# A change to a kernel

A Trainium2 kernel in raw Bass. Each change is traced through the code before it is run; then its result is given, and at the end why.

## The inputs

From the reference program:

~~~python
kernel_name = 'mk_vit_tower_postln_d1_tok_img256_r4_4946d8'
~~~

The reference program's inputs, by name, type and shape:

~~~text
x: float32 [32, 64, 64, 1]
L0_tok_p_w: float32 [3, 32]
L0_tok_p_b: float32 [32]
L0_tok_fw1: float32 [4, 32, 32, 12, 12, 2]
L0_tok_fw2: float32 [4, 32, 32, 12, 12, 2]
L0_tok_w_w: float32 [4, 32, 32]
L0_tok_w_b: float32 [4, 32]
L0_tok_bn_g: float32 [4, 32]
L0_tok_bn_b: float32 [4, 32]
L0_tok_q_w: float32 [32, 1]
L0_tok_q_b: float32 [1]
L0_attn_Wq: float32 [4, 64, 64]
L0_attn_Wk: float32 [4, 64, 64]
L0_attn_Wv: float32 [4, 64, 64]
L0_attn_Wo: float32 [4, 64, 64]
L0_attn_bo: float32 [4, 64]
L0_attn_ln1_g: float32 [4, 64]
L0_attn_ln1_b: float32 [4, 64]
L0_attn_W1: float32 [4, 64, 256]
L0_attn_b1: float32 [4, 256]
L0_attn_W2: float32 [4, 256, 64]
L0_attn_b2: float32 [4, 64]
L0_attn_ln2_g: float32 [4, 64]
L0_attn_ln2_b: float32 [4, 64]
L0_ffn_sW1: float32 [64, 64]
L0_ffn_sb1: float32 [64]
L0_ffn_sW2: float32 [64, 128]
L0_ffn_sb2: float32 [128]
L0_ffn_sW3: float32 [128, 64]
L0_ffn_sb3: float32 [64]
L0_ffn_eW1: float32 [4, 64, 128]
L0_ffn_eb1: float32 [4, 128]
L0_ffn_eW2: float32 [4, 128, 64]
L0_ffn_eb2: float32 [4, 64]
L0_ffn_eW3: float32 [4, 64, 64]
L0_ffn_eb3: float32 [4, 64]
L0_ffn_gW: float32 [64, 4]
L0_ffn_gb: float32 [4]
~~~

## The kernel

This version passes the check below. Parts that the changes do not touch are left out, as marked.

~~~python
import itertools
import numpy as np
import concourse.bass as bass
from concourse import mybir
from contextlib import ExitStack
LAYERS = 4
BATCH = 32
S = 64
CH = 32
MODES = 12
Q = 32
P = 128
# ... lines 13 to 17 left out
GRID_X, GRID_Y, GRID_ALL = 0, 128, 256
L_X, L_Y, L_PIXELS, L_SPECTRA, L_WEIGHTS, L_TURNED, L_ALL = 0, 128, 256, 512, 560, 608, 736
# ... lines 20 to 23 left out
def constants():
# ... lines 25 to 32 left out
    fwd_y = np.tile(both_y.reshape(2, Q, Q).transpose(1, 0, 2).reshape(Q, 2 * Q), (4, 1))
# ... lines 34 to 36 left out
    freq = np.stack([np.arange(MODES), S - np.concatenate([[MODES], np.arange(1, MODES)])])
    fwd_x = np.zeros((2, 2, 2, 2, 4, 8, 2, 2, Q))
    for layout in range(2):
        for xh in range(2):
            for i in range(4):
                for k in range(8):
                    angle = two_pi * x_of(layout, i, 8 * xh + k) * freq
# ... lines 44 to 50 left out
    for layout in range(2):
        x = np.array([x_of(layout, i, 4 * j + r) for i in range(4) for r in range(4) for j in range(4)])
        angle = two_pi * freq[:, :, None] * x
# ... lines 54 to 70 left out
    table = np.concatenate([
        fwd_y, front_y.reshape(P, 2 * Q),
        fwd_x.reshape(4, P, P).transpose(1, 0, 2).reshape(P, 4 * P),
        inv_x.reshape(2, P, P).transpose(1, 0, 2).reshape(P, 2 * P), inv_y.reshape(P, P), average, first, pick, sign], axis=1).astype(np.float32)
    line = np.linspace(0.0, 1.0, S, dtype=np.float32)
    grid = np.zeros((P, GRID_ALL), np.float32)
    grid[1, GRID_X:GRID_X + S] = line[[x_of(0, i, 4 * j + r) for i in range(4) for r in range(4) for j in range(4)]]
    grid[3, GRID_X:GRID_X + S] = 1.0
    grid[2, GRID_X + S:GRID_X + 2 * S] = 1.0
    with_grid = inv_y.copy()
    for t in range(4):
        with_grid[t, 0, MODES // 2, 0, t % 2] = 1.0
        with_grid[t, 0, MODES // 2, 1, t % 2] = line
    grid[:, GRID_Y:GRID_Y + P] = with_grid.reshape(P, P)
    lines = line.astype(np.float64)
    wave_x = np.exp(-1j * two_pi * np.outer(freq.reshape(2 * MODES), y)).reshape(2, MODES, S)
    wave_y = np.exp(-1j * two_pi * np.outer(ky, y))
    one = np.ones(S)
    grid_spec = np.zeros((2, 2, MODES, 2, 3, MODES))
    for f, (fx, fy) in enumerate(((lines, one), (one, lines), (one, one))):
        both = np.einsum("jk,m->jkm", wave_x @ fx, wave_y @ fy)
        for b in range(2):
            grid_spec[:, 0, :, b, f] = both.real
# ... lines 94 to 100 stand in the diff
    kh, i, k = np.meshgrid(np.arange(2), np.arange(4), np.arange(8), indexing="ij")
    x = (16 * i + 8 * kh + k).ravel()
    angle = two_pi * np.outer(freq.ravel(), x)
    for b in range(2):
        out[64 * b:64 * b + 2 * MODES, L_X + S * b:L_X + S * (b + 1)] = np.cos(angle)
        out[64 * b + Q:64 * b + Q + 2 * MODES, L_X + S * b:L_X + S * (b + 1)] = -np.sin(angle)
    for ky in range(MODES):
        pair, par = ky // 2, ky % 2
        wave = two_pi * ky * np.arange(S)
        weight = (1.0 if ky == 0 else 2.0) / (S * S)
        row = Q * (pair % 4) + 4 * (pair // 4) + 2 * par
        out[row, L_Y:L_Y + 2 * S] = weight * np.concatenate([np.cos(wave), np.sin(wave)])
        out[row + 1, L_Y:L_Y + 2 * S] = weight * np.concatenate([-np.sin(wave), np.cos(wave)])
    pixels = np.zeros((4, CH, 8, 4, 8))
    for q in range(4):
        for r in range(8):
            pixels[q, :, r, q, r] = 1.0
    out[:, L_PIXELS:L_PIXELS + 256] = pixels.reshape(P, 256)
    spectra = np.zeros((4, CH, MODES // 2, 2, 4))
    for pair in range(MODES // 2):
        for part in range(4):
            spectra[part, :, pair, pair // 4, part] = 1.0
    out[:, L_SPECTRA:L_SPECTRA + 48] = spectra.reshape(P, 48)
    weights = np.zeros((2, 2, CH, C_ALL))
    modes = 4.0 / (BATCH * float(S) ** 4)
    weights[:, :, :, C_CROSS:C_CROSS + 6] = 4.0 * modes
    weights[:, :, :, C_ENERGY:C_ENERGY + 6] = 2.0 * modes
    weights[0, :, :, C_CROSS] = 2.0 * modes
    weights[0, :, :, C_ENERGY] = 0.5 * modes
    weights[0, 0, :, C_PAIRS], weights[0, 1, :, C_PAIRS] = modes, -modes
    weights[0, 0, :, C_SELF], weights[0, 1, :, C_SELF] = 0.5 * modes, -0.5 * modes
    weights[:, :, :, C_SQUARES:C_SQUARES + 32] = 4.0 / (BATCH * S * S)
    weights[0, 0, :, C_MEAN:C_MEAN + 2] = 4.0 / (BATCH * S * S)
    out[:, L_WEIGHTS:L_WEIGHTS + C_ALL] = weights.reshape(P, C_ALL)
    return out.astype(np.float32)
def tower_layout(x, p_w, p_b, fw1, fw2, w_w, w_b, bn_g, bn_b, q_w, q_b):
    image = x.reshape(BATCH, S, S)
    where = np.array([[x_of(0, i, k) for k in range(16)] for i in range(4)])
    pixels = image[:, where, :].transpose(1, 2, 0, 3).reshape(4, 16 * BATCH * S)
    halves = image.reshape(PAIRS, 2, S, S)[:, :, where.reshape(4, 2, 8), :]
    turned = halves.transpose(1, 5, 3, 0, 2, 4).reshape(P, 2 * PAIRS * Q)
    lift = np.zeros((4, CH, 4, Q), np.float32)
    lift[0, :, :, 0:3] = p_w.T[:, None, :]
    lift[0, :, :, 3] = p_b[:, None]
    conv = np.tile(w_w.transpose(1, 0, 2).reshape(CH, LAYERS * CH), (4, 1))
    params = np.concatenate([w_b.T, bn_g.T, bn_b.T, q_w, np.broadcast_to(q_b, (CH, 1))], axis=1)
    order = np.concatenate([[0], np.arange(MODES - 1, 0, -1)])
    parts = np.stack([fw1, fw2[:, :, :, order]]).transpose(1, 5, 0, 2, 4, 6, 3)
    modes = np.stack([parts, parts[..., ::-1, :]], axis=3).reshape(LAYERS * MODES, P, 2 * MODES * CH)
    turned_back = np.zeros((P, 4 * CH), np.float32)
    turned_back[0:CH] = np.tile(w_w[LAYERS - 1].T, (1, 4))
# ... lines 152 to 157 stand in the diff
    ACT = mybir.ActivationFunctionType
    L = LAYERS
    RING = 4
    KW = MODES * 2 * CH
    KYP = MODES // 2
    OCT = 4
    QUADS = 8
    UNITS = 4 * OCT
    FU = PAIRS // 2
    BLK = 16 * 2 * S
    with ExitStack() as ctx:
        def sb(name, shape):
# ... lines 170 to 178 stand in the diff
        lift_w = sb("lift_w", [P, 4 * CH])
        lift_col = sb("lift_col", [P, 4])
        grid_t = sb("grid_t", [P, GRID_ALL])
        m_pixels = sb("m_pixels", [P, 8 * Q])
        m_spectra = sb("m_spectra", [P, 48])
        stats = sb("stats", [P, 4 * UNITS, 6])
        small = sb("small", [P, 24])
        ps = ctx.enter_context(nc.psum_tensor("ps", [P, 4096], f32))
        fwd_y = tab[:, T_FWD_Y:T_FWD_Y + 2 * Q]
        front_y = tab[:, T_FRONT_Y:T_FRONT_Y + 2 * Q]
        fwd_x = [[tab[:, T_FWD_X + P * (2 * a + r):T_FWD_X + P * (2 * a + r + 1)] for r in range(2)] for a in range(2)]
        inv_x = [tab[:, T_INV_X + P * a:T_INV_X + P * (a + 1)] for a in range(2)]
        inv_y = tab[:, T_INV_Y:T_INV_Y + P]
        sign = tab[:, T_SIGN:T_SIGN + 1]
        average = tab[:, T_AVERAGE:T_AVERAGE + P]
        first = tab[:, T_FIRST:T_FIRST + P]
        lift = wts[:, W_LIFT:W_LIFT + P]
        conv_w = [wts[:, W_CONV + CH * l:W_CONV + CH * (l + 1)] for l in range(L)]
        w_bias, bn_gain, bn_bias = ([wts[:, W_PARAMS + L * k + l:W_PARAMS + L * k + l + 1] for l in range(L)] for k in range(3))
        q_gain, q_bias = (wts[:, W_PARAMS + 3 * L + i:W_PARAMS + 3 * L + i + 1] for i in range(2))
        Vk = V[:, :].rearrange("p (k n) -> p k n", k=16)
        Vm = V[:, :].rearrange("p (m r n) -> p m r n", m=4, r=4)
        T = [A[:, BLK * i:BLK * (i + 1)] for i in range(3)]
        Y = A[:, 6144:8192]
        G = [A[:, 2048 * i:2048 * (i + 1)] for i in range(4)]
        T3 = A[:, 0:6144].rearrange("p (s k b h c) -> p b h s k c", s=3, k=16, b=2, h=2)
        W = [(r_ky[:, KW * k:KW * (k + 1)] if k < RING else A[:, KW * (k - RING):KW * (k - RING + 1)])
             .rearrange("p (k n) -> p k n", n=2 * CH) for k in range(MODES)]
        l_turned, room = A[:, 6144:7168], A[:, 7168:8192]
        l_spec, l_fixed, l_grid = room[:, 0:192], room[:, 192:576], room[:, 576:576 + 3 * MODES]
        l_waves, l_yt = MZ[:, 4096:4096 + 3 * MODES * CH], MZ[:, 5632:6144]
        grid_x, grid_y = grid_t[:, GRID_X:GRID_X + P], grid_t[:, GRID_Y:GRID_Y + P]
        last_t = r_ky[:, 0:L_ALL]
# ... lines 212 to 218 stand in the diff
        def squares_in(u):
            return range(early + 3 * u, early + 3 * u + 3)
        late = 2 * PAIRS - KYP
        def half_of_x(quad):
            return 4 * (quad % 2) if quad < 2 else 4 * (1 - quad % 2)
        def half_of_u(q, r):
            return 4 * (r % 2) if q == OCT - 1 else 4 * (r // 2)
        s_const = sem("s_const")
        s_feat = [sem(f"s_feat{q}") for q in range(OCT)]
        s_grid = sem("s_grid")
        s_zero = sem("s_zero")
        s_lift = sem("s_lift")
        s_lyt = sem("s_lyt")
        s_lspec = sem("s_lspec")
        s_min = sem("s_min")
        s_relu = sem("s_relu")
        s_T = sem("s_T")
        s_fy = sem("s_fy")
        s_Y = sem("s_Y")
        s_fx = sem("s_fx")
# ... lines 239 to 241 left out
        s_mix = sem("s_mix")
# ... lines 243 to 258 left out
        s_last = sem("s_last")
# ... lines 260 to 271 left out
        s_ua = sem("s_ua")
        s_uv = sem("s_uv")
        s_out = sem("s_out")
# ... lines 275 to 277 left out
        block = ctx.enter_context(nc.Block())
        @block.sync
        def _(sp):
            sp.dma_start(l_turned, turned).then_inc(s_const, 16)
            sp.dma_start(tab[:, :], table).then_inc(s_const, 16)
            sp.dma_start(wts[:, :], weights[:, 0:W_TURNED]).then_inc(s_const, 16)
            sp.dma_start(l_grid, grid_spectra).then_inc(s_const, 16)
            sp.dma_start(lift_col[:, :], lift_rows).then_inc(s_const, 16)
            def load_modes(l, ky):
                sp.dma_start(W[ky].rearrange("p k n -> p (k n)"), modes[l * MODES + ky]).then_inc(s_rload[ky], 16)
            def load_pixels(q):
                sp.dma_start(Vk[0:P:Q, :, 512 * q:512 * (q + 1)],
                             pixels.rearrange("p (k n) -> p k n", k=16)[:, :, 512 * q:512 * (q + 1)]).then_inc(s_feat[q], 16)
            for ky in range(MODES):
                load_modes(0, ky)
            sp.dma_start(grid_t[:, :], grid[:, 0:GRID_ALL]).then_inc(s_grid, 16)
            for q in range(OCT):
                load_pixels(q)
            for l in range(1, L):
                for ky in range(RING):
                    sp.wait_ge(s_mix, KYP * (l - 1) + ky // 2 + 1)
                    load_modes(l, ky)
                sp.wait_ge(s_fy, FU * l)
# ... lines 301 to 313 stand in the diff
                pool.wait_ge(s_rload[ky], 16 * (l + 1))
                nc.gpsimd.tensor_scalar(W[ky][:, :, 0:CH], W[ky][:, :, 0:CH], sign, 0.0, ALU.mult, ALU.add).then_inc(s_rky, 1)
            pool.wait_ge(s_const, 80)
            for l in range(L):
                for ky in range(MODES):
                    negate(l, ky)
        @block.scalar
        def _(act):
            act.wait_ge(s_lift, 3)
            nc.scalar.copy(l_spec, bank(1)[:, 0:MODES * PAIRS]).then_inc(s_lspec, 1)
            scale, bias = small[:, 0:1], small[:, 1:2]
            for l in range(L):
                def relu(n):
                    pair = Vk[:, :, P * n:P * (n + 1)]
                    nc.scalar.activation(pair, pair, ACT.Relu, bias=bias, scale=scale).then_inc(s_relu, 1)
                def square(m):
                    act.wait_ge(s_conv, m + 1)
                    nc.scalar.activation(bank(6, 2), bank(6, 2), ACT.Square,
                                         accum_out=tally[:, C_SQUARES + m:C_SQUARES + m + 1]).then_inc(s_square, 1)
                def energy(k):
# ... lines 334 to 339 left out
                if 0 < l < L - 1:
                    for n in range(PAIRS):
                        relu(n)
                if l == L - 1:
# ... lines 344 to 349 left out
                    for u in range(FU):
                        for i, m in enumerate(squares_in(u)):
# ... lines 352 to 354 left out
                    for k in range(KYP):
# ... lines 356 to 360 left out
                    nc.scalar.copy(z_one[:, 0:384], bank(0)[:, 0:384]).then_inc(s_onea, 1)
                    act.wait_ge(s_oney, 1)
                    nc.scalar.copy(g_one[:, 0:512], bank(2)).then_inc(s_ga, 1)
                    act.wait_ge(s_pbias, 1)
                    act.wait_ge(s_u0, 1)
                    nc.scalar.activation(u_out[:, 0:512], bank(4), ACT.Identity, bias=small[:, 14:15], scale=1.0).then_inc(s_ua, 1)
# ... lines 367 to 377 left out
        def _(dve):
# ... lines 379 to 406 left out
            for l in range(L):
# ... lines 408 to 417 left out
                def spectra_x(u):
                    dve.wait_ge(s_fx, PAIRS * (l - 1) + 2 * u + 2)
                    src = bank(4 + (2 * (u % 2) if l < L - 1 else 0), 2).rearrange("p (i n) -> p i n", i=2)[:, :, 0:MODES * CH]
# ... lines 421 to 439 left out
                if l == L - 1:
# ... lines 441 to 444 left out
                    for k in range(KYP):
                        dve.wait_ge(s_mix, KYP * l + k + 1)
                        kept = MZ[:, 1024 * k:1024 * k + 768]
                        nc.vector.tensor_copy(kept.rearrange("p (h n) -> p h n", h=2),
                                              bank(2 * (k % 2), 2).rearrange("p (h n) -> p h n", h=2)[:, :, 0:384]).then_inc(s_kept, 1)
                        dve.wait_ge(s_kept, k + 1)
                        if k:
                            dve.wait_ge(s_Z, KYP * l + k + 1)
                        nc.vector.scalar_tensor_tensor(out=spent[0].rearrange("p (h n) -> p h n", h=2),
                                                       in0=bank(4, 2).rearrange("p (h n) -> p h n", h=2)[:, :, 0:384], scalar=1.0,
                                                       in1=kept.rearrange("p (h n) -> p h n", h=2), op0=ALU.mult, op1=ALU.mult,
                                                       accum_out=tally[:, C_CROSS + k:C_CROSS + k + 1]).then_inc(s_Z, 1)
                        if k == 0:
                            dve.wait_ge(s_Z, KYP * l + 1)
# ... lines 459 to 463 left out
                    dve.wait_ge(s_last, 32)
                    dve.wait_ge(s_energy, KYP)
                    dve.wait_ge(s_square, 2 * PAIRS)
                    dve.wait_ge(s_Z, KYP * l + KYP + 1)
                    link(nc.vector.tensor_tensor(weighed, tally, last_t[:, L_WEIGHTS:L_WEIGHTS + C_ALL], ALU.mult))
# ... lines 469 to 481 left out
                    nc.vector.tensor_scalar(m_spectra[:, :], last_t[:, L_SPECTRA:L_SPECTRA + 48], small[:, 15:16], None,
# ... lines 483 to 485 left out
                    nc.vector.tensor_scalar(m_pixels[:, :], last_t[:, L_PIXELS:L_PIXELS + 256], small[:, 17:18], None,
# ... lines 487 to 491 left out
                    nc.vector.tensor_copy(z_one[:, 384:768], bank(1)[:, 0:384]).then_inc(s_onev, 1)
# ... lines 493 to 495 left out
                    nc.vector.tensor_copy(g_one[:, 512:1024], bank(3)).then_inc(s_gv, 1)
                    dve.wait_ge(s_pbias, 1)
                    dve.wait_ge(s_u0, 2)
                    nc.vector.tensor_scalar(u_out[:, 512:1024], bank(5), small[:, 14:15], None, ALU.add).then_inc(s_uv, 1)
# ... lines 500 to 503 left out
                for k in range(KYP):
                    if l == 0 and k + 3 < KYP:
                        lifted(k + 3)
                    dve.wait_ge(s_mix, KYP * l + k + 1)
# ... lines 508 to 548 left out
        def _(pe):
# ... lines 550 to 563 left out
            for l in range(L):
# ... lines 565 to 578 left out
                def forward_x(u, p):
                    pe.wait_ge(s_Y, PAIRS * (l - 1) + 2 * u + p + 1)
                    at_least(pe, s_S, FU * (l - 1) + (u - 1 if l < L - 1 else u))
                    y = Y[:, 1024 * p:1024 * (p + 1)].rearrange("p (c s) -> p c s", s=Q)
                    pair = 1 - p if u % 3 == 1 else p
                    for ri in range(2):
                        last = nc.tensor.matmul(bank(4 + (2 * (u % 2) if l < L - 1 else 0) + pair)[:, 0:MODES * CH], fwd_x[layout][ri],
# ... lines 586 to 598 left out
                if l:
                    pe.wait_ge(s_norm, l)
                    if l == L - 1:
# ... lines 602 to 604 left out
                    for u in range(FU):
                        between = squares_in(u) if l == L - 1 else ()
# ... lines 607 to 619 left out
                ring = 4 if l < L - 1 else 2
                for k in range(KYP):
# ... lines 622 to 624 left out
                    if l == L - 1:
                        at_least(pe, s_kept, k - 1)
                    elif k >= 4:
                        pe.wait_ge(s_Z, KYP * l + k - 3)
# ... lines 629 to 637 left out
                    if l == L - 1:
                        convolve(late + k)
                        if k:
                            pe.wait_ge(s_Z, KYP * l + k + 1)
# ... lines 642 to 650 left out
                    last.then_inc(s_mix, 1)
                if l == L - 1:
                    break
                def inverse_x(quad):
                    base = half_of_x(quad)
                    if l == 0:
                        at = 512 * base + P * KYP
                        nc.tensor.matmul(ps[:, at:at + P], lift_w[0:64, :], grid_x[0:64, :], start=True, stop=True, tile_position=(0, 0))
                    for k in range(KYP):
# ... lines 660 to 665 left out
                def unit(q, r):
# ... lines 667 to 678 left out
                    done = 2 * (UNITS * l + 4 * q + r)
# ... lines 680 to 687 left out
                    pe.wait_ge(s_half, done + 1)
                    inverse_y(2).then_inc(s_U, 1)
                    pe.wait_ge(s_half, done + 2)
                    inverse_y(3).then_inc(s_U, 1)
                pe.wait_ge(s_Z, KYP * (l + 1))
# ... lines 693 to 726 left out
            pe.wait_ge(s_bn, 3 * (L - 1) + 2)
# ... lines 728 to 730 left out
            nc.tensor.matmul(bank(7)[:, 0:1], last_t[0:Q, L_TURNED:], small[0:Q, 15:16], start=True, stop=True,
                             tile_position=(0, 0)).then_inc(s_wp, 1)
            pe.wait_ge(s_masks, 1)
            for k in range(KYP):
# ... lines 735 to 748 left out
            def waves_of(h):
                nc.tensor.matmul(bank(4 + h), last_t[:, L_X:L_X + P], g_one[:, 512 * h:512 * (h + 1)],
# ... lines 751 to 755 left out
            for h in range(2):
                for t in range(8):
                    for b in range(2):
                        for ri in range(2):
                            at = 64 * b + Q * ri
                            image = 16 * h + 8 * b + t
                            last = nc.tensor.matmul(bank(2 + h)[at:at + 2 * MODES, S * t:S * (t + 1)],
                                                    z_one[:, image:image + BATCH * (2 * MODES - 1) + 1:BATCH],
                                                    last_t[:, L_Y + S * ri:L_Y + S * (ri + 1)], start=True, stop=True, tile_position=(0, at))
            last.then_inc(s_oney, 1)
            pe.wait_ge(s_p, 2)
            nc.tensor.matmul(bank(6)[:, 4:5], first, small[:, 16:17], start=True, stop=True).then_inc(s_wp, 1)
            pixels_of(0, range(4, 8))
            pe.wait_ge(s_ga, 1)
            waves_of(0)
            pixels_of(1, range(8))
            pe.wait_ge(s_gv, 1)
            waves_of(1)
DEPTH = 4
EMB = 64
HEADS = 8
DH = EMB // HEADS
FF = 4 * EMB
TILES = BATCH * S // P
GROUPS = 4
GT = TILES // GROUPS
GP = GT // 2
GH = GT * HEADS
GW = GT * EMB
# ... lines 785 to 790 stand in the diff
def token_layout(Wq, Wk, Wv, Wo, bo, ln1_g, ln1_b, W1, b1, W2, b2, ln2_g, ln2_b):
    out = np.zeros((DEPTH, P, W_LAYER), np.float32)
    for l in range(DEPTH):
        for par in range(2):
            rows = slice(EMB * par, EMB * (par + 1))
            cols = EMB * par
            out[l, rows, W_QV + cols:W_QV + cols + EMB] = Wq[l]
            out[l, rows, W_QV + P + cols:W_QV + P + cols + EMB] = Wv[l]
            out[l, rows, W_K + cols:W_K + cols + EMB] = Wk[l]
            out[l, rows, W_O + cols:W_O + cols + EMB] = Wo[l]
            out[l, rows, W_1:W_1 + FF] = W1[l]
            out[l, rows, W_BO] = bo[l]
            out[l, rows, W_BO + 1] = b2[l]
            for i, v in enumerate((ln1_g, ln1_b, ln2_g, ln2_b)):
                out[l, rows, W_LN + i] = v[l]
        for c in range(2):
            out[l, :, W_2 + EMB * c:W_2 + EMB * (c + 1)] = W2[l, P * c:P * (c + 1)]
            out[l, :, W_B1 + c] = b1[l, P * c:P * (c + 1)]
    return out
def mixture_layout(sW1, sb1, sW2, sb2, sW3, sb3, eW1, eb1, eW2, eb2, eW3, eb3, gW, gb):
    out = np.zeros((P, E_ALL), np.float32)
    for par in range(2):
        rows = slice(EMB * par, EMB * (par + 1))
        for e in range(EXPERTS):
# ... lines 815 to 819 left out
        out[rows, E_G + EXPERTS * par:E_G + EXPERTS * (par + 1)] = gW
# ... lines 821 to 823 left out
    for e in range(EXPERTS):
        out[:, E_2 + EMB * e:E_2 + EMB * (e + 1)] = eW2[e]
        out[:, E_B1 + e] = eb1[e]
        for t in range(TILES):
            at = E_B3 + EMB * (t % 8)
            out[EXPERTS * t + e, at:at + EMB] = eb3[e]
    out[:, E_S3:E_S3 + EMB] = sW3
    out[:, E_SB2] = sb2
    out[:, E_GB:E_GB + EXPERTS] = gb
    return out
def token_constants():
    own = np.kron(np.eye(2 * HEADS), np.ones((DH, DH)))
    mean = np.kron(np.eye(2), np.full((EMB, 1), 1.0 / EMB))
    prefer = np.tile(np.arange(EXPERTS, 0.0, -1.0), (P, 1))
    natural = np.zeros((2, 2, 4, 8, 2, 4, 2, 8))
    for b, kh, i, k in itertools.product(range(2), range(2), range(4), range(8)):
        natural[b, kh, i, k, b, i, kh, k] = 1.0
    return np.concatenate([np.eye(P), own, np.eye(P) - np.kron(np.eye(2), np.full((EMB, EMB), 1.0 / EMB)), mean, prefer,
                           natural.reshape(P, P)], axis=1).astype(np.float32)
def token_kernel(nc, tower_out, layers, mixture, table, out):
    f32 = mybir.dt.float32
    ALU = mybir.AluOpType
    ACT = mybir.ActivationFunctionType
    X_AXIS = mybir.AxisListType.X
    SCALE = DH ** -0.25
    G = GROUPS
    NX = TILES * EMB
    with ExitStack() as ctx:
        def sb(name, shape):
# ... lines 853 to 865 stand in the diff
        kqT = sb("kqT", [P, GROUPS, 2, GW])
        vs = sb("vs", [P, NX])
        cx = sb("cx", [P, 2 * NX])
        oT = sb("oT", [P, NX])
        gl = sb("gl", [P, 4 * NX])
        wl = sb("wl", [P, DEPTH, W_LAYER])
# ... lines 872 to 878 stand in the diff
        st = sb("st", [P, 12, TILES])
        hst = sb("hst", [P, 4, TILES * HEADS])
        kst = sb("kst", [P, 4, TILES])
        gates = sb("gates", [P, 9, TILES * EXPERTS])
        ps = ctx.enter_context(nc.psum_tensor("tps", [P, 4096], f32))
# ... lines 884 to 897 stand in the diff
        s_link = sem("s_link")
        s_utr = sem("s_utr")
        s_uraw = sem("s_uraw")
        s_ucen = sem("s_ucen")
        s_u0T = sem("s_u0T")
        s_bcol = sem("s_bcol")
        s_bc = sem("s_bc")
        s_wcen = sem("s_wcen")
        s_sq = sem("s_sq")
        s_var = sem("s_var")
        s_ln = sem("s_ln")
        s_r = sem("s_r")
        s_rb = sem("s_rb")
        s_tiny = sem("s_tiny")
        s_h0 = sem("s_h0")
        s_h = sem("s_h")
        s_kqv = sem("s_kqv")
        s_ks = sem("s_ks")
        s_qs = sem("s_qs")
        s_ke = sem("s_ke")
# ... lines 918 to 926 left out
        s_out = sem("s_attn")
# ... lines 928 to 967 left out
        h2 = sb("h2", [P, 12 * 512])
        M1, MT, M3, MV, MO = 0, 18, 39, 41, 42
        M2 = [19, 20, 21, 22, 27, 28, 29, 30, 31, 32, 33, 34]
        MC = [23, 24, 25, 26, 35, 36, 37, 38]
        HALF = NX // 2
        def mbank(i, n=HALF):
            return ps[:, 512 * (i % 8):512 * (i % 8) + n]
        def hidden_1(i):
            e = (i // 2) % 4
            bias = wm[:, E_B1 + e:E_B1 + e + 1] if i < 16 else wm[:, E_SB1:E_SB1 + 1]
            return h1[:, HALF * i:HALF * (i + 1)], bias
        def hidden_2(i):
            ep = (i // 2) % 2
            bias = wm[:, E_SB2:E_SB2 + 1] if 4 <= i < 8 else wm[:, E_B2 + ep:E_B2 + ep + 1]
            return h2[:, HALF * i:HALF * (i + 1)], bias
        first_v = [i for i in range(18) if i % 2 and i >= 9]
        second_v = [5, 7]
        def taken(owned, n):
            v = sum(i < n for i in owned)
            return v, n - v
# ... lines 988 to 996 stand in the diff
            for h in range(2):
                sp.wait_ge(s_nrm, h + 1)
                for b in range(2):
                    rows, at = slice(S * b, S * (b + 1)), BATCH // 2 * h + 8 * b
                    sp.dma_start(out[at:at + 8].rearrange("t x y -> x t y"),
                                 nrm[rows, HALF * h:HALF * (h + 1)].rearrange("p (t y) -> p t y", y=S)).then_inc(s_done, 16)
            sp.wait_ge(s_done, 64)
        @block.gpsimd
        def _(pool):
            for l in range(DEPTH):
                for which in range(2):
                    pool.wait_ge(s_wl[l], 16)
                    for g in range(G):
                        pool.wait_ge(s_h0, (2 * l + which) * G + g + 1)
                        gain, bias = (wl[:, l, W_LN + 2 * which + i:W_LN + 2 * which + i + 1] for i in range(2))
                        nc.gpsimd.tensor_scalar(part(hT, g), part(h0T, g), gain, bias, ALU.mult, ALU.add).then_inc(s_h, 1)
            for g in range(G):
                pool.wait_ge(s_x, (2 * DEPTH - 2) * G + g + 1)
# ... lines 1015 to 1021 stand in the diff
                nc.scalar.copy(part(h0T, g), bank(g, 0)).then_inc(s_uraw, 1)
            act.wait_ge(s_tiny, 1)
            def deviation(n, ready, done):
                for g in range(G):
                    act.wait_ge(ready, n * G + g + 1)
                    nc.scalar.activation(dev[:, GT * g:GT * (g + 1)], bank(g, 0, 0, GT), ACT.Sqrt,
                                         bias=tiny[:, 0:1]).then_inc(done, 1)
            loads = [0]
            def preload(f):
                loads[0] += 1
                nc.scalar.activation(tiny[:, 1 + loads[0]:2 + loads[0]], tiny[:, 0:1], f)
            def square(l, which):
                for g in range(G):
                    n = 2 * l + which
                    if n:
                        act.wait_ge(s_x, (n - 1) * G + g + 1)
                    else:
                        act.wait_ge(s_u0T, g + 1)
                    nc.scalar.activation(part(sqT, g), part(xT if n else u0T, g), ACT.Square).then_inc(s_sq, 1)
            for l in range(DEPTH):
# ... lines 1042 to 1045 left out
                for g in range(G):
                    act.wait_ge(s_ks, l * G + g + 1)
                    nc.scalar.activation(part(ke, g), part(ks, g), ACT.Exp, scale=SCALE).then_inc(s_ke, 1)
                    act.wait_ge(s_qs, l * G + g + 1)
                    nc.scalar.activation(part(qe, g), part(qs, g), ACT.Exp, scale=SCALE).then_inc(s_qe, 1)
                    nc.scalar.copy(part(vs, g), bank(g, 1)).then_inc(s_vs, 1)
                for g in range(G):
                    act.wait_ge(s_ktr, l * G + g + 1)
                    act.wait_ge(s_qtr, l * G + g + 1)
                    nc.scalar.copy(kqT[:, g].rearrange("p a n -> p (a n)"), bank(g, 0, 0, 2 * GW)).then_inc(s_kqT, 1)
                preload(ACT.Sqrt)
                for g in range(G):
                    act.wait_ge(s_out, l * G + g + 1)
                    nc.scalar.copy(part(oT, g), bank(g, 0)).then_inc(s_oT, 1)
# ... lines 1060 to 1062 left out
                for g in range(G):
                    act.wait_ge(s_ff, l * G + g + 1)
                    for c in range(2):
                        nc.scalar.activation(part(gl, g, 4)[:, 2 * GW * c:2 * GW * (c + 1)].rearrange("p (a n) -> p a n", a=2),
                                             bank(g, 0, 0, 1024).rearrange("p (a n) -> p a n", a=2)[:, :, GW * c:GW * (c + 1)],
                                             ACT.Gelu, bias=wl[:, l, W_B1 + c:W_B1 + c + 1]).then_inc(s_gl, 1)
            preload(ACT.Sqrt)
            for g in range(G):
                act.wait_ge(s_x, (2 * DEPTH - 1) * G + g + 1)
                nc.scalar.activation(part(sqT, g), part(xT, g), ACT.Square).then_inc(s_zsq, 1)
# ... lines 1073 to 1101 left out
        def _(dve):
# ... lines 1103 to 1107 left out
            dve.wait_ge(s_cst, 16)
            nc.vector.memset(tiny[:, 0:1], EPS).then_inc(s_tiny, 1)
            for g in range(G):
                dve.wait_ge(s_ucen, g + 1)
                nc.vector.tensor_copy(part(u0T, g), bank(g, 1)).then_inc(s_u0T, 1)
            def centre_layer(l):
# ... lines 1114 to 1116 left out
                for i, w in enumerate((wo, w2)):
# ... lines 1118 to 1122 left out
            def scaled(l, which):
# ... lines 1124 to 1127 left out
                for g in range(G):
                    dve.wait_ge(s_rb, n * G + g + 1)
                    nc.vector.tensor_tensor(part(h0T, g), part(xT if n else u0T, g), bank(g, 0), ALU.mult).then_inc(s_h0, 1)
            def residual(l, which, done, b):
                for g in range(G):
                    dve.wait_ge(done, l * G + g + 1)
# ... lines 1134 to 1136 left out
                    nc.vector.scalar_tensor_tensor(out=part(xT, g), in0=bank(g, b), scalar=bcol[:, 2 * l + which:2 * l + which + 1],
                                                   in1=part(zb if last_one else xT if l or which else u0T, g),
                                                   op0=ALU.add, op1=ALU.add).then_inc(s_x, 1)
            def centre_mixture():
                dve.wait_ge(s_wm, 16)
                third = [(wm[:, at:at + EMB * n].rearrange("p (n c) -> p n c", c=EMB), n) for at, n in ((E_3, 2), (E_S3, 1), (E_B3, 8))]
                for i, (w, n) in enumerate(third):
# ... lines 1144 to 1147 left out
            for l in range(DEPTH):
# ... lines 1149 to 1151 left out
                for g, n in ((0, 1), (1, 1), (2, 2)):
                    dve.wait_ge(s_kqv, l * G + g + n)
                    both = ps[:, 1024 * g:1024 * (g + n)].rearrange("p (g n) -> p g n", g=n)
                    k4 = both[:, :, 0:GW].rearrange("p g (i n) -> p g i n", n=S)
                    q4 = both[:, :, GW:2 * GW].rearrange("p g (h d) -> p g h d", d=DH)
# ... lines 1157 to 1159 left out
                    nc.vector.tensor_tensor(ks[:, GW * g:GW * (g + n)].rearrange("p (g i n) -> p g i n", g=n, n=S), k4,
                                            kmax.unsqueeze(3).broadcast_to([P, n, GT, S]), ALU.subtract).then_inc(s_ks, n)
                    link(nc.vector.reduce_max(hmax, q4, X_AXIS))
                    nc.vector.tensor_tensor(qs[:, GW * g:GW * (g + n)].rearrange("p (g h d) -> p g h d", g=n, d=DH), q4,
                                            hmax.unsqueeze(3).broadcast_to([P, n, GH, DH]), ALU.subtract).then_inc(s_qs, n)
                for g in (0, 2):
                    dve.wait_ge(s_ke, l * G + g + 2)
                    ksum, krec = kst[:, 1, GT * g:GT * (g + 2)], kst[:, 2, GT * g:GT * (g + 2)]
                    link(nc.vector.reduce_sum(ksum, ke[:, GW * g:GW * (g + 2)].rearrange("p (i n) -> p i n", n=S), X_AXIS))
                    nc.vector.reciprocal(krec, ksum).then_inc(s_krec, 2)
                    dve.wait_ge(s_qe, l * G + g + 2)
                    q3 = qe[:, GW * g:GW * (g + 2)].rearrange("p (h d) -> p h d", d=DH)
# ... lines 1172 to 1174 left out
                    nc.vector.tensor_tensor(qs[:, GW * g:GW * (g + 2)].rearrange("p (h d) -> p h d", d=DH), q3,
# ... lines 1176 to 1198 left out
            for g in range(G):
                dve.wait_ge(s_zrb, g + 1)
                dve.wait_ge(s_x, (2 * DEPTH - 1) * G + g + 1)
                nc.vector.tensor_tensor(part(hT, g), part(xT, g), bank(g, 0), ALU.mult).then_inc(s_nT, 1)
            dve.wait_ge(s_gate, 1)
            dve.wait_ge(s_wm, 16)
            te = [P, TILES, EXPERTS]
            def gate(i):
                return gates[:, i, :].rearrange("p (t e) -> p t e", e=EXPERTS)
# ... lines 1208 to 1211 left out
            link(nc.vector.tensor_tensor(gate(2), mbank(7, TILES * EXPERTS).rearrange("p (t e) -> p t e", e=EXPERTS),
                                         wm[:, E_GB:E_GB + EXPERTS].unsqueeze(1).broadcast_to(te), ALU.add))
# ... lines 1214 to 1246 left out
                    dve.wait_ge(s_m2a, taken(second_v, i + 1)[1])
                    dst, _ = hidden_2(i)
                    nc.vector.tensor_tensor(dst, dst, mbank(MC[4 * half + n]), ALU.mult).then_inc(s_hs, 1)
                if half == 0:
                    for i in second_v:
                        dve.wait_ge(s_m2, i + 1)
                        dst, bias = hidden_2(i)
                        nc.vector.tensor_scalar(dst, mbank(M2[i]), bias, 0.0, ALU.add, ALU.max).then_inc(s_m2v, 1)
            dve.wait_ge(s_sb3, 2)
            for h in range(2):
                dve.wait_ge(s_m3, h + 1)
                nc.vector.scalar_tensor_tensor(out=zT[:, HALF * h:HALF * (h + 1)], in0=mbank(M3 + h), scalar=bcol[:, 2 * DEPTH:2 * DEPTH + 1],
                                               in1=hT[:, HALF * h:HALF * (h + 1)], op0=ALU.add, op1=ALU.add).then_inc(s_zT, 1)
            for h in range(2):
                dve.wait_ge(s_edev, h + 1)
                link(nc.vector.reciprocal(rdev[:, 8 * h:8 * (h + 1)], dev[:, 8 * h:8 * (h + 1)]))
                dve.wait_ge(s_etr, h + 1)
                nc.vector.tensor_tensor(nrm[:, HALF * h:HALF * (h + 1)].rearrange("p (t e) -> p t e", e=EMB),
                                        mbank(MO + h).rearrange("p (t e) -> p t e", e=EMB),
# ... lines 1266 to 1280 stand in the diff
            def token_variance(g):
                for t in range(GP):
                    last = nc.tensor.matmul(bank(g, 0, 2 * t, 2), part(sqT, g)[:, P * t:P * (t + 1)], mean, start=True, stop=True)
                return last
            def spread_over_features(g):
                for t in range(GP):
                    for par in range(2):
                        r = rdev[:, GT * g + 2 * t + par:GT * g + 2 * t + par + 1].broadcast_to([P, EMB])
                        last = nc.tensor.matmul(bank(g, 0, P * t, P)[EMB * par:EMB * (par + 1), :], r, ident, start=True, stop=True)
                return last
            def variance(l, which):
                n = 2 * l + which
                for g in range(G):
                    pe.wait_ge(s_sq, n * G + g + 1)
                    token_variance(g).then_inc(s_var, 1)
                for g in range(G):
                    pe.wait_ge(s_r, n * G + g + 1)
                    spread_over_features(g).then_inc(s_rb, 1)
            for l in range(DEPTH):
# ... lines 1300 to 1304 left out
                for g in range(G):
                    pe.wait_ge(s_h, 2 * l * G + g + 1)
                    h = part(hT, g)
                    nc.tensor.matmul(bank(g, 0), w[:, W_K:W_K + P], h, start=True, stop=True)
                    for i in range(2):
                        for t in range(GP):
                            last = nc.tensor.matmul(bank(g, i, GW * (1 - i))[:, P * t:P * (t + 1)], h[:, P * t:P * (t + 1)],
# ... lines 1312 to 1314 left out
                for g in range(G):
                    pe.wait_ge(s_ke, l * G + g + 1)
                    pe.wait_ge(s_qs, l * G + g + 1)
                    for t in range(GP):
                        last = nc.tensor.transpose(bank(g, 0, P * t, P), part(ke, g)[:, P * t:P * (t + 1)], ident)
# ... lines 1320 to 1322 left out
                for g in range(G):
                    pe.wait_ge(s_qn, l * G + g + 1)
                    for t in range(GP):
                        last = nc.tensor.transpose(bank(g, 0, GW + P * t, P), part(qs, g)[:, P * t:P * (t + 1)], ident)
# ... lines 1327 to 1329 left out
                for g in range(G):
                    pe.wait_ge(s_kqT, l * G + g + 1)
                    pe.wait_ge(s_vs, l * G + g + 1)
                    for t in range(GP):
                        for b in range(2):
                            rows = slice(S * b, S * (b + 1))
                            last = nc.tensor.matmul(bank(g, b, P * t, P), kqT[rows, g, 0, P * t:P * (t + 1)],
                                                    part(vs, g)[rows, P * t:P * (t + 1)], start=True, stop=True,
                                                    tile_position=(S * b, 0))
                    last.then_inc(s_ctx, 1)
                for g in range(G):
                    pe.wait_ge(s_cx, l * G + g + 1)
                    for i in range(GT):
                        last = nc.tensor.matmul(bank(g, 0, S * i, S), part(cx, g, 2)[:, P * i:P * (i + 1)],
                                                kqT[:, g, 1, S * i:S * (i + 1)], start=True, stop=True)
                    last.then_inc(s_out, 1)
                nc.tensor.matmul(bank(3, 1, 0, 2), centre, w[:, W_BO:W_BO + 2], start=True, stop=True).then_inc(s_bcol, 1)
                pe.wait_ge(s_wcen, 2 * l + 1)
                for g in range(G):
# ... lines 1349 to 1351 left out
                    nc.tensor.matmul(bank(g, 1), w[:, W_O:W_O + P], part(oT, g), start=True, stop=True).then_inc(s_wo, 1)
                variance(l, 1)
                for g in range(G):
                    pe.wait_ge(s_h, (2 * l + 1) * G + g + 1)
                    for c in range(2):
                        for par in range(2):
                            rows = slice(EMB * par, EMB * (par + 1))
                            last = nc.tensor.matmul(bank(g, par, GW * c), w[rows, W_1 + P * c:W_1 + P * (c + 1)],
                                                    part(hT, g)[rows, :], start=True, stop=True, tile_position=(EMB * par, 0))
                    last.then_inc(s_ff, 1)
                pe.wait_ge(s_wcen, 2 * l + 2)
                for g in range(G):
                    pe.wait_ge(s_gl, 2 * (l * G + g + 1))
                    for c in range(2):
                        for par in range(2):
                            last = nc.tensor.matmul(bank(g, 0)[EMB * par:EMB * (par + 1), :], w[:, W_2 + EMB * c:W_2 + EMB * (c + 1)],
                                                    part(gl, g, 4)[:, GW * (2 * c + par):GW * (2 * c + par + 1)],
# ... lines 1369 to 1377 left out
            nc.tensor.matmul(mbank(5, 1), centre, wm[:, E_SB3:E_SB3 + 1], start=True, stop=True).then_inc(s_sb3, 1)
# ... lines 1379 to 1394 left out
            def first_layer(i):
# ... lines 1396 to 1400 left out
                if i < 16:
                    half, e, par = i // 8, (i // 2) % 4, i % 2
                    rows = slice(EMB * par, EMB * (par + 1))
                    last = nc.tensor.matmul(mbank(M1 + i), wm[rows, E_1 + HID * e:E_1 + HID * (e + 1)],
                                            hT[rows, HALF * half:HALF * (half + 1)], start=True, stop=True, tile_position=(EMB * par, 0))
                else:
                    last = nc.tensor.matmul(mbank(M1 + i), wm[:, E_S1:E_S1 + P], hT[:, HALF * (i - 16):HALF * (i - 15)], start=True, stop=True)
# ... lines 1408 to 1412 left out
            for t in range(TILES // 2):
                last = nc.tensor.matmul(mbank(7, TILES * EXPERTS)[:, 2 * EXPERTS * t:2 * EXPERTS * (t + 1)], hT[:, P * t:P * (t + 1)],
                                        wm[:, E_G:E_G + 2 * EXPERTS], start=True, stop=True)
# ... lines 1416 to 1440 left out
            def spread_gates(half):
                for ep in range(2):
                    for par in range(2):
                        freed(MC[4 * half + 2 * ep + par])
                    for n in range(4):
                        for par in range(2):
                            at = EMB * par + Q * half
                            rows = slice(at, at + Q)
                            for e2 in range(2):
                                one = EMB * par + EXPERTS * tile_of(half, par, n) + 2 * ep + e2
# ... lines 1451 to 1495 left out
def kernel(**inputs):
# ... lines 1497 to 1503 left out
    table, grid, grid_spectra = constants()
    arrays = {
        "pixels": pixels, "weights": weights, "modes": modes, "table": table, "grid": grid,
# ... lines 1507 to 1509 left out
        "token_table": token_constants(),
# ... lines 1511 to 1516 left out
    scratch = nc.dram_tensor("tower_out", (16, PAIRS * 512), f32, kind="Internal").ap()
    tower_kernel(nc, *(a["in_" + k] for k in ("pixels", "turned", "weights", "lift_rows", "modes", "table", "grid",
# ... lines 1519 to 1522 left out
~~~

## The check

Each version is built for the chip and then run in the instruction-level simulator with its race detector on. The run must end, and the outputs must be finite and agree with the reference within bounds. A version can fail by a data race, a semaphore race, a deadlock, NaN or inf, wrong values, a read of memory that it has not written, or a refusal by the build. The simulator fills memory that was never written with NaN and refuses most reads of bytes that still belong to an earlier tile.

## Change 1, to the kernel above

~~~diff
--- before.py
+++ after.py
@@ -94,7 +94,7 @@
             grid_spec[:, 1, :, b, f] = both.imag
     spectra = np.zeros((2, 2, Q, 3 * MODES), np.float32)
     spectra[:, :, 0:2 * MODES] = grid_spec.reshape(2, 2, 2 * MODES, 3 * MODES)
-    return table, np.concatenate([grid, last_tables(freq)], axis=1), spectra.reshape(P, 3 * MODES)
+    return table, np.concatenate([grid, last_tables(freq), token_constants()[:, NATURAL:], token_constants()[:, 2 * P:3 * P]], axis=1), spectra.reshape(P, 3 * MODES)
 def last_tables(freq):
     two_pi = 2.0 * np.pi / S
     out = np.zeros((P, L_TURNED))
@@ -152,6 +152,10 @@
     weights = np.concatenate([lift.reshape(P, P), conv, np.tile(params, (4, 1)), turned_back], axis=1)
     lift_rows = np.tile(np.concatenate([p_w.T, p_b[:, None]], axis=1), (4, 1))
     return [np.ascontiguousarray(a) for a in (pixels, turned, weights, lift_rows, modes)]
+KEPT_TOKENS, KEPT_TABLE, KEPT_ALL = 0, 1024, 1280
+ROOM = 8192
+shared = ExitStack()
+rooms = []
 def tower_kernel(nc, pixels, turned, weights, lift_rows, modes, table, grid, grid_spectra, tower_out):
     f32 = mybir.dt.float32
     ALU = mybir.AluOpType
@@ -170,9 +174,10 @@
             return ctx.enter_context(nc.sbuf_tensor(name, shape, f32))
         def sem(name):
             return ctx.enter_context(nc.semaphore(name))
+        A = shared.enter_context(nc.sbuf_tensor("room", [P, ROOM], f32))
+        rooms.append(A)
         V = sb("V", [P, 16 * BATCH * S])
         MZ = sb("MZ", [P, MODES * 512])
-        A = sb("A", [P, 8192])
         r_ky = sb("r_ky", [P, RING * MODES * 2 * CH])
         tab = sb("tab", [P, T_ALL])
         wts = sb("wts", [P, W_TURNED])
@@ -212,7 +217,8 @@
         tally = stats[:, :, :].rearrange("p n s -> p (n s)")[:, 0:C_ALL]
         weighed = stats[:, :, :].rearrange("p n s -> p (n s)")[:, C_ALL:2 * C_ALL]
         spent = [A[:, 6144:6912], A[:, 6912:7680]]
-        z_one, g_one, u_out = A[:, 0:768], A[:, 1024:2048], A[:, 2048:3072]
+        z_one, g_one = A[:, 2048:2816], A[:, 3072:4096]
+        u_out, kept_table = A[:, KEPT_TOKENS:KEPT_TABLE], A[:, KEPT_TABLE:KEPT_ALL]
         def bank(i, n=1):
             return ps[:, 512 * i:512 * (i + n)]
         early = 2 * PAIRS - 3 * FU - KYP
@@ -301,13 +307,13 @@
                 for ky in range(RING, MODES):
                     load_modes(l, ky)
             sp.wait_ge(s_mix, KYP * (L - 1) + 2)
-            sp.dma_start(last_t[:, 0:L_TURNED], grid[:, GRID_ALL:]).then_inc(s_last, 16)
+            sp.dma_start(last_t[:, 0:L_TURNED], grid[:, GRID_ALL:GRID_ALL + L_TURNED]).then_inc(s_last, 16)
             sp.dma_start(last_t[:, L_TURNED:], weights[:, W_TURNED:]).then_inc(s_last, 16)
-            rows = tower_out.rearrange("a (r n) -> (a r) n", r=8)
-            for h, done in enumerate((s_ua, s_uv)):
-                sp.wait_ge(done, 1)
-                sp.dma_start(rows[:, 512 * h:512 * (h + 1)], u_out[:, 512 * h:512 * (h + 1)]).then_inc(s_out, 16)
-            sp.wait_ge(s_out, 32)
+            sp.wait_ge(s_mix, KYP * L)
+            sp.dma_start(kept_table, grid[:, GRID_ALL + L_TURNED:]).then_inc(s_out, 16)
+            sp.wait_ge(s_out, 16)
+            sp.wait_ge(s_ua, 1)
+            sp.wait_ge(s_uv, 1)
         @block.gpsimd
         def _(pool):
             def negate(l, ky):
@@ -785,6 +791,7 @@
 EXPERTS = 4
 HID = 128
 W_QV, W_K, W_O, W_1, W_2 = 0, 256, 384, 512, 768
+NATURAL = 3 * P + 2 + EXPERTS
 W_LN, W_B1, W_BO, W_LAYER = 896, 900, 902, 904
 E_1, E_2, E_3, E_S1, E_S2, E_S3 = 0, 512, 768, 896, 1024, 1152
 E_G, E_B1, E_B2, E_SB1, E_SB2, E_GB, E_B3, E_SB3, E_ALL = 1216, 1224, 1228, 1230, 1231, 1232, 1236, 1748, 1749
@@ -853,13 +860,16 @@
             return ctx.enter_context(nc.sbuf_tensor(name, shape, f32))
         def sem(name):
             return ctx.enter_context(nc.semaphore(name))
-        u0 = sb("u0", [P, NX])
-        u0T = sb("u0T", [P, NX])
-        xT = sb("xT", [P, NX])
-        sqT = sb("sqT", [P, NX])
-        h0T = sb("h0T", [P, NX])
-        hT = sb("hT", [P, NX])
-        qs = sb("qs", [P, NX])
+        ctx.callback(shared.close)
+        kept = rooms.pop()
+        def in_room(i):
+            return kept[:, KEPT_ALL + NX * i:KEPT_ALL + NX * (i + 1)]
+        u0T = in_room(0)
+        xT = in_room(1)
+        sqT = in_room(2)
+        h0T = in_room(3)
+        hT = in_room(4)
+        qs = in_room(5)
         qe = sb("qe", [P, NX])
         ks = sb("ks", [P, NX])
         ke = sb("ke", [P, NX])
@@ -872,7 +882,7 @@
         wsum = sb("wsum", [P, DEPTH, 4])
         bcol = sb("bcol", [P, 2 * DEPTH + 1])
         wm = sb("wm", [P, E_ALL])
-        cst = sb("cst", [P, 4 * P + 2 + EXPERTS])
+        cst = sb("cst", [P, NATURAL])
         dev = sb("dev", [P, TILES])
         rdev = sb("rdev", [P, TILES])
         tiny = sb("tiny", [P, 2 + 4 * DEPTH + 3])
@@ -884,14 +894,14 @@
         zT, zsq, nrm, coT, zb = qs, qe, ke, vs, ks
         ident, own, centre = (cst[:, P * i:P * (i + 1)] for i in range(3))
         mean, prefer = cst[:, 3 * P:3 * P + 2], cst[:, 3 * P + 2:3 * P + 2 + EXPERTS]
-        natural = cst[:, 3 * P + 2 + EXPERTS:]
+        u0, natural, first_centre = (kept[:, a:b] for a, b in ((KEPT_TOKENS, KEPT_TABLE), (KEPT_TABLE, KEPT_TABLE + P),
+                                                               (KEPT_TABLE + P, KEPT_ALL)))
         def bank(g, i, at=0, n=GW):
             return ps[:, 512 * (2 * g + i) + at:512 * (2 * g + i) + at + n]
         def part(a, g, k=1):
             return a[:, k * GW * g:k * GW * (g + 1)]
         def stat(i, g):
             return st[:, i, GT * g:GT * (g + 1)]
-        s_u = [sem(f"s_tokens{g}") for g in range(GROUPS)]
         s_wl = [sem(f"s_wl{l}") for l in range(DEPTH)]
         s_wm = sem("s_wm")
         s_cst = sem("s_cst")
@@ -988,9 +998,6 @@
         block = ctx.enter_context(nc.Block())
         @block.sync
         def _(sp):
-            for g in range(G):
-                rows = tower_out.rearrange("a (r n) -> (a r) n", r=8)
-                sp.dma_start(part(u0, g), rows[:, GW * g:GW * (g + 1)]).then_inc(s_u[g], 16)
             for l in range(1, DEPTH):
                 sp.dma_start(wl[:, l, :], layers[l]).then_inc(s_wl[l], 16)
             sp.dma_start(wm[:, :], mixture).then_inc(s_wm, 16)
@@ -1015,7 +1022,7 @@
                 nc.gpsimd.tensor_tensor(part(zb, g), part(xT, g), part(u0T, g), ALU.add).then_inc(s_zb, 1)
         @block.scalar
         def _(act):
-            nc.scalar.dma_start(cst[:, :], table).then_inc(s_cst, 16)
+            nc.scalar.dma_start(cst[:, :], table[:, 0:NATURAL]).then_inc(s_cst, 16)
             nc.scalar.dma_start(wl[:, 0, :], layers[0]).then_inc(s_wl[0], 16)
             for g in range(G):
                 act.wait_ge(s_utr, g + 1)
@@ -1266,15 +1273,14 @@
                                         rdev[:, 8 * h:8 * (h + 1)].unsqueeze(2).broadcast_to([P, 8, EMB]), ALU.mult).then_inc(s_nrm, 1)
         @block.tensor
         def _(pe):
-            pe.wait_ge(s_cst, 16)
             for g in range(G):
-                pe.wait_ge(s_u[g], 16)
                 for t in range(GP):
                     last = nc.tensor.matmul(bank(g, 0, P * t, P), part(u0, g)[:, P * t:P * (t + 1)], natural, start=True, stop=True)
                 last.then_inc(s_utr, 1)
             for g in range(G):
                 pe.wait_ge(s_uraw, g + 1)
-                nc.tensor.matmul(bank(g, 1), centre, part(h0T, g), start=True, stop=True).then_inc(s_ucen, 1)
+                nc.tensor.matmul(bank(g, 1), first_centre, part(h0T, g), start=True, stop=True).then_inc(s_ucen, 1)
+            pe.wait_ge(s_cst, 16)
             def warm(n):
                 for _ in range(n):
                     nc.tensor.matmul(bank(0, 1, GW), centre, cst[:, 0:GW], start=True, stop=True)
~~~

### Trace

1. The hunks in order:
- `constants()`: the `grid` array gains `token_constants()[:, NATURAL:]` and `token_constants()[:, 2 * P:3 * P]`.
- Globals: `KEPT_*`, `ROOM`, `shared`, `rooms`.
- Tower: `A` comes from `shared` and is allocated first.
- Tower views: `z_one` 2048:2816, `g_one` 3072:4096, `u_out` 0:1024, `kept_table` 1024:1280.
- Tower sync: bounded `last_t` slice, no `tower_out` stores, one DMA to `kept_table` on `s_out`, then waits on `s_out`, `s_ua`, `s_uv`.
- `NATURAL`: new constant.
- Token buffers: u0T, xT, sqT, h0T, hT and qs become slices of the room. `cst` narrows; `u0`, `natural` and `first_centre` come from the room; `s_u` and its loads go.
- Token scalar: shorter table DMA. Token tensor: `s_cst` wait moved after the centring matmuls.

2. Constant columns. `token_constants` concatenates eye 128, own 128, centre 128, mean 2, prefer 4, natural 128, 518 in all. `NATURAL = 3*128 + 2 + 4 = 390`, so `[:, 390:]` is natural (128 wide) and `[:, 256:384]` is centre. `grid` is then 256 + 608 + 128 + 128 = 1120 wide. `grid[:, GRID_ALL:GRID_ALL + L_TURNED]` is 256:864, matching `last_t[:, 0:608]`. `grid[:, 864:]` is 256 wide, matching 1024:1280. Natural lands at 1024:1152 and centre at 1152:1280, exactly the slices named `natural` and `first_centre`. All parts are float32. Both names are resolved when `kernel` runs, after the module is loaded.

3. Room lifetime. Does the tower's exit free `A`? It is entered in `shared`, not `ctx`, so no. It is the first buffer allocated and stays at the base while V, MZ and the rest are popped. In the token kernel `ctx.callback(shared.close)` is registered before every `sb`, and an ExitStack unwinds last-in first, so the room is released last. `rooms.pop()` yields the handle the tower appended. After `close` the ExitStack can be entered again if the build repeats.

4. Space. The tower's sum is unchanged. The token kernel replaces 7 * 1024 words by 8192 and drops 128: +896 words, 3584 bytes. Printed token buffers: room 8192, qe/ks/ke 3072, kqT 2048, vs 1024, cx 2048, oT 1024, gl 4096, wl 3616, wm 1749, cst 390, stats near 1400, h2 6144. That is about 34,800 words; an 18 * 512 `h1` would bring about 44,000, or 176,000 bytes, against about 208 KiB usable per the Trainium skill (SBUF). The declaration of `h1` is left out; the margin covers it at full size.

5. `kept_table` DMA. In the last layer `A[0:6144]` holds `W[4..11]`, 768 words each; 1024:1280 lies in `W[5]` (768:1536). Could the DMA overwrite weights still being read? Each layer increments `s_mix` six times: 6 after layer 0, 18 after layer 2, 24 after k = 5 of layer 3. `sp.wait_ge(s_mix, KYP * L)` waits for 24, the last mixing group. The Trainium skill (TensorE) says matmuls complete in program order, so every read of `W[5]` is over. The pool's `negate` write of `W[5]` precedes those matmuls, and this is the same kind of chain through `s_mix` that `load_modes` relies on for `ky` below `RING`. T's older use of those columns ended before `load_modes(3, 5)`. `s_out` reaches only 16 and is waited for at 16.

6. Moved tower views. `z_one` at 2048:2816 falls in `W[6]` and `W[7]`; previously it sat in `W[4]`. It is copied from banks 0 and 1, which the PE fills after `s_masks`, issued behind all 24 mixing groups, so those weights are dead. The exact wait before the copy is left out, but it guards bank data made after the mixing. `g_one` at 3072:4096 is in `W[8]`, `W[9]`, written by ScalarE after `s_oney` and by VectorE in the sequence after `z_one`. `u_out` 0:1024 touches `W[4]`, `W[5]`, written after `s_u0`. The ranges 0:1024, 1024:1280, 2048:2816, 3072:4096 and `spent` 6144:7680 are pairwise disjoint. The largest strided read of `z_one` starts at 31 and ends at 31 + 32*23 = 767, inside 768.

7. Is the kept data what DRAM used to return? `tower_out` (16, 8192) viewed with r = 8 becomes 128 rows of 1024, and row p held `u_out[p, :]`. The token load put columns 256g:256g+256 in `part(u0, g)`. Now `part(u0, g)` slices the same columns directly. Same values. Group 0 is 0:256, group 3 is 768:1024.

8. Ordering across the two kernels. The old data passed through waited DMAs; now PE reads `u0` with no wait of its own. Its writers are ScalarE (`s_ua`) and VectorE (`s_uv`), and sync waits for both as well as `s_out` >= 16 before the tower block ends. The open question is whether the block's end joins the engines. Semaphores and SBUF of the tower are released, and the SBUF is reused by the token kernel on every engine: for instance VectorE's memset of `tiny` after `s_cst`. That reuse rests on the same join, and sync carries completion into it. PE's first write to `tps` banks 0 to 7 against ScalarE's read of bank 4 and VectorE's read of bank 5 is ordered likewise by `s_ua` and `s_uv`. The join's own lines are not printed.

9. Token room slices. `in_room(i)` starts at 1280 + 1024i: u0T 1280, xT 2304, sqT 3328, h0T 4352, hT 5376, qs 6400:7424. All are under 8192, disjoint, and clear of 0:1280. Each name is written before use: h0T by ScalarE's copy after `s_utr`, u0T after `s_ucen`, the rest as before. The old tower readers of those columns (PE on `z_one`, `g_one`) finished before `s_u0`. The names are now access patterns; further slicing and `rearrange` of one is already done with `room` and `T`.

10. Moved wait. Before `pe.wait_ge(s_cst, 16)` PE touches only `u0`, `natural`, `h0T`, `first_centre`; no `cst` column. `warm` and all later users of `ident`, `mean`, `centre` follow it. VectorE keeps its own `s_cst` wait. `cst[:, 0:GW]` is 256 of 390. No deadlock: ScalarE issues the table DMA before any wait. Printed lines hold no remaining use of `s_u`, and `tower_out` is simply unused.

11. Weighing. No certain fault appears. The riskiest access is PE's read of `u0` and `natural` at the start of the token kernel, closed by sync's waits on `s_out`, `s_ua` and `s_uv` before the block ends. The residual risk is in left-out lines and that block join. The forecast is a pass.

Verdict before the run: it passes the check (chance of passing: 84 in 100).

### Result

The version passed the check. It also gave the right result on a Trainium2 chip.

## Why change 1 passed

A near version read memory that it had not written, or went out of bounds:

~~~text
RuntimeError: Attempt to read data for sbuf tensor kept (id: 19) accessed memory that's potentially conflicting with
  - A (line 171, 
~~~

From that version to this one:

~~~diff
--- before.py
+++ after.py
@@ -154,4 +154,7 @@
     return [np.ascontiguousarray(a) for a in (pixels, turned, weights, lift_rows, modes)]
 KEPT_TOKENS, KEPT_TABLE, KEPT_ALL = 0, 1024, 1280
+ROOM = 8192
+shared = ExitStack()
+rooms = []
 def tower_kernel(nc, pixels, turned, weights, lift_rows, modes, table, grid, grid_spectra, tower_out):
     f32 = mybir.dt.float32
@@ -172,5 +175,6 @@
         def sem(name):
             return ctx.enter_context(nc.semaphore(name))
-        A = sb("A", [P, 8192])
+        A = shared.enter_context(nc.sbuf_tensor("room", [P, ROOM], f32))
+        rooms.append(A)
         V = sb("V", [P, 16 * BATCH * S])
         MZ = sb("MZ", [P, MODES * 512])
@@ -857,11 +861,14 @@
         def sem(name):
             return ctx.enter_context(nc.semaphore(name))
-        kept = sb("kept", [P, KEPT_ALL])
-        u0T = sb("u0T", [P, NX])
-        xT = sb("xT", [P, NX])
-        sqT = sb("sqT", [P, NX])
-        h0T = sb("h0T", [P, NX])
-        hT = sb("hT", [P, NX])
-        qs = sb("qs", [P, NX])
+        ctx.callback(shared.close)
+        kept = rooms.pop()
+        def in_room(i):
+            return kept[:, KEPT_ALL + NX * i:KEPT_ALL + NX * (i + 1)]
+        u0T = in_room(0)
+        xT = in_room(1)
+        sqT = in_room(2)
+        h0T = in_room(3)
+        hT = in_room(4)
+        qs = in_room(5)
         qe = sb("qe", [P, NX])
         ks = sb("ks", [P, NX])
~~~

The weak point is ownership of bytes. The token kernel's PE matmuls read `u0`, `natural` and `first_centre`, which only the tower wrote, and no load refills them. `A = shared.enter_context(nc.sbuf_tensor("room", [P, ROOM], f32))` keeps the allocation past the tower's `ctx`. `rooms.append(A)` and `kept = rooms.pop()` hand over the same handle, and `ctx.callback(shared.close)` frees it only when the token kernel unwinds.

The near version used `A = sb("A", [P, 8192])`, freed with the tower, and `kept = sb("kept", [P, KEPT_ALL])`, a new tensor. Both came first in their kernels, so they likely shared a base address, with the data physically in place. The message still reports a read of "sbuf tensor kept" conflicting with "A (line 171". It names no reading instruction; likely it is the first PE matmul on `u0`. The deciding rule comes from the message and the stated check: the simulator refuses most reads of bytes through a tensor while they belong to another one. The near version on a chip: not run.

Within the room, `sp.wait_ge(s_mix, KYP * L)`, value 24, holds the table DMA behind the last read of `W[5]` (columns 768:1536).

The trace in hindsight. The forecast was right. Step 3 decided it: lifetime past the tower's exit, one handle appended and popped, release last. Step 11 ranked PE's unwaited read as riskier than ownership, where the near version actually failed, but step 3 had already closed that. The recounts hold: 390, 1120, +3584 bytes, 24, 767, and the room slices ending at 7424. Step 4 assumed the size of `h1`; steps 6 and 9 leaned on left-out lines around `s_masks` and `s_u0`; step 8 left the block's join open. The pass with the race detector settles space and, for the simulator, the order at the join. The correct chip result is a separate observation and agrees.

To carry over. When a second kernel takes data from SBUF that a first kernel left there, check that one allocation stays open across both and that the reads go through that same handle; most reads of that data through a new tensor at a matching address are refused by the simulator.
